# A change to a kernel

A Trainium2 kernel in raw Bass. Each change is traced through the code before it is run; then its result is given, and at the end why.

## The inputs

From the reference program:

~~~python
kernel_name = 'mk_adaln_ffn_d1_seqx_r8_1e8ca2'
~~~

The reference program's inputs, by name, type and shape:

~~~text
x: float32 [32, 32, 256]
itok_B_1_198: int32 [32]
L0_cond_weights: float32 [200, 32, 32]
L0_ffn_expert_bias: float32 [8]
L0_ffn_gate_w: float32 [8, 256]
L0_ffn_w1: float32 [8, 128, 256]
L0_ffn_w2: float32 [8, 256, 128]
L0_ffn_w3: float32 [8, 128, 256]
L0_ffn_sw1: float32 [128, 256]
L0_ffn_sw2: float32 [256, 128]
L0_ffn_sw3: float32 [128, 256]
~~~

## The kernel

This version passes the check below. Lines that stand in the diff are not repeated here, as marked.

~~~python
from contextlib import ExitStack
import concourse.bass as bass
# ... lines 3 to 8 stand in the diff
ACT = mybir.ActivationFunctionType
AX_X = mybir.AxisListType.X
P = 128
BATCH, CH, DIM = 32, 32, 256
KT = DIM // P
TOKENS = BATCH * CH
TILES = TOKENS // P
PER_TILE = P // CH
GROUPS = 2
GT = TOKENS // GROUPS
GTILES = TILES // GROUPS
EXPERTS = 8
# ... lines 21 to 28 stand in the diff
            return ctx.enter_context(nc.sbuf_tensor(name, shape, dt))
        def psum(name, shape):
            return ctx.enter_context(nc.psum_tensor(name, shape, F32))
        def sem(name):
            return ctx.enter_context(nc.semaphore(name))
        x_in = sb("x_in", [P, TILES, DIM])
        index_sb = sb("index_sb", [BATCH, 1], I32)
        cond_rows = sb("cond_rows", [BATCH, CH, CH])
# ... lines 37 to 44 stand in the diff
        xt_hi = sb("xt_hi", [P, KT, TOKENS], F32R)
        xt_lo = sb("xt_lo", [P, KT, TOKENS], F32R)
        w13_hi = [sb(f"w13_hi{i}", [P, W13], F32R) for i in range(2)]
        w13_lo = [sb(f"w13_lo{i}", [P, W13], F32R) for i in range(2)]
# ... lines 49 to 60 stand in the diff
        sa = [sb(f"sa{i}", [P, GT]) for i in range(2)]
        sbb = [sb(f"sb{i}", [P, GT]) for i in range(2)]
        silu = [sb(f"silu{i}", [P, GT]) for i in range(2)]
        hidden = [sb(f"hidden{i}", [P, GT]) for i in range(2)]
# ... lines 65 to 103 stand in the diff
        hidden_ready = sem("hidden_ready")
        hid_hi_ready = sem("hid_hi_ready")
        hid_lo_ready = sem("hid_lo_ready")
        summed = sem("summed")
        w13_hi_ready = sem("w13_hi_ready")
        w13_lo_ready = sem("w13_lo_ready")
        w2_hi_ready = sem("w2_hi_ready")
        w2_lo_ready = sem("w2_lo_ready")
# ... lines 112 to 137 stand in the diff
                    sp.dma_start(out[:, m, g * GT:(g + 1) * GT],
                                 result[:, m, g * GT:(g + 1) * GT]).then_inc(out_stored, 16)
            sp.wait_ge(out_stored, 16 * GROUPS * KT)
        @block.gpsimd
        def _(pool):
            pool.wait_ge(index_loaded, 16)
# ... lines 144 to 359 stand in the diff
                        if m == 0 and i == 2:
                            pe.wait_ge(hid_lo_ready, n + 1)
# ... lines 362 to 388 stand in the diff
    import concourse.bacc as bacc
    from concourse.bass_utils import run_bass_kernel_spmd
    x = np.asarray(x)
    x_tiles = x.reshape(TILES, P, DIM).transpose(1, 0, 2)
    residual = x.reshape(TOKENS, KT, P).transpose(2, 1, 0)
    def turned(w, sw):
        return np.concatenate([np.asarray(sw)[None], np.asarray(w)]).transpose(2, 0, 1)
    def halves(w):
        return w.reshape(KT, P, EXPERTS + 1, 1, HID).transpose(1, 2, 0, 3, 4)
    w13 = np.concatenate([halves(turned(L0_ffn_w1, L0_ffn_sw1)), halves(turned(L0_ffn_w3, L0_ffn_sw3))], axis=3)
    w2 = turned(L0_ffn_w2, L0_ffn_sw2)
    weights = np.concatenate([w13.reshape(P, EXPERTS + 1, W13), w2], axis=2)
    gate = np.asarray(L0_ffn_gate_w).T.reshape(KT, P, EXPERTS).transpose(1, 0, 2)
    arrays = {
        "x": x_tiles,
        "index": np.asarray(itok_B_1_198).reshape(BATCH, 1),
        "cond_w": np.asarray(L0_cond_weights).reshape(-1, CH * CH),
        "bias": np.asarray(L0_ffn_expert_bias),
        "gate": gate,
        "weights": weights,
        "residual": residual,
    }
    arrays = {name: np.ascontiguousarray(a) for name, a in arrays.items()}
    nc = bacc.Bacc("TRN2", target_bir_lowering=False, num_devices=1)
    args = [nc.dram_tensor(name, a.shape, mybir.dt.from_np(a.dtype), kind="ExternalInput").ap()
            for name, a in arrays.items()]
    scratch = nc.dram_tensor("scratch", (EXPERTS * TILES, P), F32, kind="Internal").ap()
    out = nc.dram_tensor("out", (P, KT, TOKENS), F32, kind="ExternalOutput").ap()
    adaln_ffn_kernel(nc, *args, scratch, out)
    got = run_bass_kernel_spmd(nc, [arrays], core_ids=[0]).results[0]["out"]
    return got.transpose(2, 1, 0).reshape(BATCH, CH, DIM)
~~~

## The check

Each version is built for the chip and then run in the instruction-level simulator with its race detector on. The run must end, and the outputs must be finite and agree with the reference within bounds. A version can fail by a data race, a semaphore race, a deadlock, NaN or inf, wrong values, a read of memory that it has not written, or a refusal by the build. The simulator fills memory that was never written with NaN and refuses most reads of bytes that still belong to an earlier tile. The race detector takes semaphore waits and drains, with what follows from them, as order. Queue order serves between TensorE's matmuls and transposes, except in the row-tile case below; on another engine it does not order a compute instruction's write after an earlier compute instruction's read, whatever the distance. It also counts as data races, when nothing orders them, two engines on one PSUM bank and 32-partition quadrant, reads included; two matmuls from different row tiles of one tiling mode into one bank and quadrant; and two Pool instructions in which different Q7 cores both read or both write the same 16 partitions, the cores being counted from each operand's start partition. A wait on an engine's compute instruction covers its earlier compute instructions. Most reads of SBUF or PSUM bytes last written under another tensor's name are refused, padding included.

## Change 1, to the kernel above

~~~diff
--- before.py
+++ after.py
@@ -3,6 +3,7 @@
 from concourse import mybir
 F32 = mybir.dt.float32
 F32R = mybir.dt.float32r
+BF16 = mybir.dt.bfloat16
 I32 = mybir.dt.int32
 U32 = mybir.dt.uint32
 ALU = mybir.AluOpType
@@ -21,8 +22,9 @@
 HID = 128
 W13 = KT * 2 * HID
 WCOLS = W13 + DIM
-STEPS = GROUPS * (EXPERTS + 1)
+PAIRS = EXPERTS // 2
 HBUFS = 4
+WARM_UP = 20
 def adaln_ffn_kernel(nc, x, index, cond_w, bias, gate, weights, residual, scratch, out):
     with ExitStack() as ctx:
         def sb(name, shape, dt=F32):
@@ -37,8 +39,9 @@
         cond_turned = sb("cond_turned", [CH, CH, BATCH])
         cond_diag = sb("cond_diag", [P, TILES, P])
         gate_in = sb("gate_in", [P, KT, EXPERTS])
-        gate_hi = sb("gate_hi", [P, KT, EXPERTS], F32R)
-        gate_lo = sb("gate_lo", [P, KT, EXPERTS], F32R)
+        gate_hi = sb("gate_hi", [P, KT, P], F32R)
+        gate_lo = sb("gate_lo", [P, KT, P], F32R)
+        logit_t = sb("logit_t", [EXPERTS, TOKENS])
         bias_sb = sb("bias_sb", [P, EXPERTS])
         w_in = sb("w_in", [P, EXPERTS + 1, WCOLS])
         residual_sb = sb("residual_sb", [P, KT, TOKENS])
@@ -49,12 +52,24 @@
         w2_hi = [sb(f"w2_hi{i}", [P, DIM], F32R) for i in range(2)]
         w2_lo = [sb(f"w2_lo{i}", [P, DIM], F32R) for i in range(2)]
         identity = sb("identity", [P, P])
-        earlier = sb("earlier", [P, EXPERTS, EXPERTS])
         score = sb("score", [P, TILES, EXPERTS])
         biased = sb("biased", [P, TILES, EXPERTS])
-        above = sb("above", [P, TILES, EXPERTS, EXPERTS])
-        tied = sb("tied", [P, TILES, EXPERTS, EXPERTS])
-        rank = sb("rank", [P, TILES, EXPERTS])
+        top = sb("top", [P, TILES, 8])
+        within = sb("within", [P, TILES, EXPERTS])
+        second = sb("second", [P, TILES, EXPERTS])
+        second_count = sb("second_count", [P, TILES, EXPERTS])
+        both = sb("both", [P, TILES])
+        served = sb("served", [P, TILES, EXPERTS])
+        eights = sb("eights", [P, 1])
+        falling_i = sb("falling_i", [1, EXPERTS], I32)
+        falling = sb("falling", [1, EXPERTS])
+        count8 = sb("count8", [1, EXPERTS])
+        key = sb("key", [1, EXPERTS])
+        key_sorted = sb("key_sorted", [1, EXPERTS])
+        used = sb("used", [1, EXPERTS])
+        unkeyed = sb("unkeyed", [1, EXPERTS])
+        order = sb("order", [1, 2 * EXPERTS], I32)
+        pairs = sb("pairs", [1, 1], I32)
         chosen = sb("chosen", [P, EXPERTS, TILES])
         chosen_t = sb("chosen_t", [EXPERTS * TILES, P])
         scale = sb("scale", [P, EXPERTS, TOKENS])
@@ -65,39 +80,48 @@
         hid_hi = [sb(f"hid_hi{i}", [P, GT], F32R) for i in range(HBUFS)]
         hid_lo = [sb(f"hid_lo{i}", [P, GT], F32R) for i in range(HBUFS)]
         result = sb("result", [P, KT, TOKENS])
-        warm = sb("warm", [P, 1])
+        warm = sb("warm", [P, GT], BF16)
         a_ps = [psum(f"a_ps{i}", [P, GT]) for i in range(2)]
         b_ps = [psum(f"b_ps{i}", [P, GT]) for i in range(2)]
         out_ps = [[psum(f"out_ps{m}{g}", [P, GT]) for g in range(GROUPS)] for m in range(KT)]
+        logit_ps = (a_ps[1], b_ps[1])
         score_ps = a_ps[1][:, 0:TILES * EXPERTS]
         chosen_ps = b_ps[1][0:EXPERTS * TILES, 0:P]
+        count_ps = b_ps[1][0:1, P:P + TILES * EXPERTS]
         index_loaded = sem("index_loaded")
         x_loaded = [sem(f"x_loaded{g}") for g in range(GROUPS)]
         gate_loaded = sem("gate_loaded")
         shared_loaded = sem("shared_loaded")
         routed_loaded = sem("routed_loaded")
         residual_loaded = sem("residual_loaded")
+        gather_started = sem("gather_started")
         cond_gathered = sem("cond_gathered")
+        warm_zeroed = sem("warm_zeroed")
         diag_zeroed = sem("diag_zeroed")
         cond_turned_ready = sem("cond_turned_ready")
         diag_ready = sem("diag_ready")
-        identity_blank = sem("identity_blank")
+        constants_blank = sem("constants_blank")
         constants_ready = sem("constants_ready")
         mixed_ready = sem("mixed_ready")
         xt_hi_ready = sem("xt_hi_ready")
         xt_lo_ready = sem("xt_lo_ready")
         gate_hi_ready = sem("gate_hi_ready")
         gate_lo_ready = sem("gate_lo_ready")
-        gate_done = sem("gate_done")
+        logit_done = sem("logit_done")
+        logit_t_ready = sem("logit_t_ready")
+        logit_turned = sem("logit_turned")
         score_ready = sem("score_ready")
         routing = sem("routing")
+        served_ready = sem("served_ready")
         chosen_ready = sem("chosen_ready")
         chosen_turned = sem("chosen_turned")
+        counted = sem("counted")
+        ordering = sem("ordering")
+        order_ready = sem("order_ready")
         chosen_t_ready = sem("chosen_t_ready")
         scale_written = sem("scale_written")
         scale_loaded = sem("scale_loaded")
         ab_ready = sem("ab_ready")
-        ab_used = sem("ab_used")
         sa_ready = sem("sa_ready")
         sb_ready = sem("sb_ready")
         silu_ready = sem("silu_ready")
@@ -112,26 +136,40 @@
         result_ready = sem("result_ready")
         out_stored = sem("out_stored")
         block = ctx.enter_context(nc.Block())
+        def pairs_to_run(engine):
+            engine.wait_ge(order_ready, 2)
+            return engine.value_load(pairs[0:1, 0:1], min_val=1, max_val=PAIRS)
+        def expert_of(engine, turn):
+            at = turn - 1
+            cell = order[0:1, at:at + 1] if isinstance(at, int) else order[0:1, bass.ds(at, 1)]
+            return engine.value_load(cell, min_val=0, max_val=EXPERTS - 1)
         @block.sync
         def _(sp):
             sp.dma_start(index_sb[:], index).then_inc(index_loaded, 16)
-            for g in range(GROUPS):
-                sp.dma_start(x_in[:, g * GTILES:(g + 1) * GTILES, :],
-                             x[:, g * GTILES:(g + 1) * GTILES, :]).then_inc(x_loaded[g], 16)
+            sp.dma_start(x_in[:, 0:GTILES, :], x[:, 0:GTILES, :]).then_inc(x_loaded[0], 16)
+            sp.wait_ge(gather_started, 1)
+            sp.dma_start(x_in[:, GTILES:TILES, :], x[:, GTILES:TILES, :]).then_inc(x_loaded[1], 16)
             sp.dma_start(gate_in[:], gate).then_inc(gate_loaded, 16)
             sp.dma_start(bias_sb[:], bias.partition_broadcast(P)).then_inc(gate_loaded, 16)
             sp.dma_start(w_in[:, 0, :], weights[:, 0, :]).then_inc(shared_loaded, 16)
-            half = EXPERTS // 2
-            for e in (1, 1 + half):
-                sp.dma_start(w_in[:, e:e + half, :], weights[:, e:e + half, :]).then_inc(routed_loaded, 16)
+            for e in (1, 1 + PAIRS):
+                sp.dma_start(w_in[:, e:e + PAIRS, :], weights[:, e:e + PAIRS, :]).then_inc(routed_loaded, 16)
+            sp.dma_start(residual_sb[:], residual).then_inc(residual_loaded, 16)
             sp.wait_ge(chosen_t_ready, 1)
             sp.dma_start(scratch, chosen_t[:]).then_inc(scale_written, 16)
+            rows = scratch.rearrange("(e t) c -> e (t c)", e=EXPERTS)
+            def load_scale(turn, cell):
+                e = expert_of(sp, turn)
+                sp.dma_start(scale[:, cell, :], rows[bass.ds(e, 1), :].to_broadcast([P, TOKENS])).then_inc(scale_loaded, 16)
+            running = pairs_to_run(sp)
             sp.wait_ge(scale_written, 16)
-            row = scratch.rearrange("r c -> (r c)")
-            for e in (0, half):
-                sp.dma_start(scale[:, e:e + half, :].rearrange("p e t -> p (e t)"),
-                             row[e * TOKENS:(e + half) * TOKENS].partition_broadcast(P)).then_inc(scale_loaded, 16)
-            sp.dma_start(residual_sb[:], residual).then_inc(residual_loaded, 16)
+            for turn in (1, 2):
+                load_scale(turn, turn - 1)
+            with sp.Fori(1, PAIRS) as i:
+                with sp.If(running > i):
+                    sp.wait_ge(scale_loaded, i * 32)
+                    for k in (1, 2):
+                        load_scale(i * 2 + k, bass.ds(i * 2 + (k - 1), 1))
             for g in range(GROUPS):
                 for m in range(KT):
                     sp.wait_ge(result_ready, g * KT + m + 1)
@@ -144,216 +182,263 @@
             pool.indirect_dma_start(
                 out=cond_rows[:].rearrange("b c d -> b (c d)"), out_offset=None,
                 in_=cond_w, in_offset=bass.IndirectOffsetOnAxis(ap=index_sb[:].bitcast(U32), axis=0),
+                engine_sem=gather_started,
             ).then_inc(cond_gathered, 16)
-            pool.memset(identity[:], 0.0).then_inc(identity_blank, 1)
-            pool.memset(earlier[:], 1.0).then_inc(identity_blank, 1)
-            pool.wait_ge(identity_blank, 2)
+            pool.memset(identity[:], 0.0).then_inc(constants_blank, 1)
+            pool.memset(within[:], 1.0).then_inc(constants_blank, 1)
+            pool.memset(eights[:], 8.0).then_inc(constants_ready, 1)
+            pool.memset(order[:], 0).then_inc(constants_ready, 1)
+            pool.iota(falling_i[:], pattern=[[-1, EXPERTS]], base=EXPERTS - 1,
+                      channel_multiplier=0).then_inc(constants_ready, 1)
+            pool.wait_ge(constants_blank, 2)
             pool.affine_select(out=identity[:], in_=identity[:], compare_op=ALU.not_equal, fill=1.0,
                                base=0, pattern=[[-1, P]], channel_multiplier=1).then_inc(constants_ready, 1)
-            pool.affine_select(out=earlier[:], in_=earlier[:], compare_op=ALU.is_gt, fill=0.0,
-                               base=0, pattern=[[1, EXPERTS], [-1, EXPERTS]],
-                               channel_multiplier=0).then_inc(constants_ready, 1)
-            def w13_low(e, slot, source):
-                pool.wait_ge(w13_hi_ready, e + 1)
+            pool.memset(within[:, :, 0:1], 0.0).then_inc(constants_ready, 1)
+            def w13_low(turn, slot, source):
+                pool.wait_ge(w13_hi_ready, turn + 1)
                 pool.tensor_tensor(w13_lo[slot][:], w_in[:, source, 0:W13], w13_hi[slot][:].bitcast(F32),
                                    ALU.subtract).then_inc(w13_lo_ready, 1)
-            def w2_low(e, slot, source):
-                pool.wait_ge(w2_hi_ready, e + 1)
+            def w2_low(turn, slot, source):
+                pool.wait_ge(w2_hi_ready, turn + 1)
                 pool.tensor_tensor(w2_lo[slot][:], w_in[:, source, W13:WCOLS], w2_hi[slot][:].bitcast(F32),
                                    ALU.subtract).then_inc(w2_lo_ready, 1)
+            def pair(turn):
+                first, then, next_ = (expert_of(pool, turn + k) for k in range(3))
+                w13_low(turn + 1, 0, bass.ds(then + 1, 1))
+                w2_low(turn, 1, bass.ds(first + 1, 1))
+                w13_low(turn + 2, 1, bass.ds(next_ + 1, 1))
+                w2_low(turn + 1, 0, bass.ds(then + 1, 1))
             w13_low(0, 0, 0)
-            w13_low(1, 1, 1)
             w2_low(0, 0, 0)
-            with pool.Fori(0, EXPERTS // 2 - 1) as i:
-                for k in (1, 2):
-                    e = i * 2 + k
-                    w13_low(e + 1, (k + 1) % 2, bass.ds(e + 1, 1))
-                    w2_low(e, k % 2, bass.ds(e, 1))
-            w13_low(EXPERTS, 0, EXPERTS)
-            w2_low(EXPERTS - 1, 1, EXPERTS - 1)
-            w2_low(EXPERTS, 0, EXPERTS)
+            running = pairs_to_run(pool)
+            w13_low(1, 1, bass.ds(expert_of(pool, 1) + 1, 1))
+            pair(1)
+            with pool.Fori(1, PAIRS) as i:
+                with pool.If(running > i):
+                    pair(i * 2 + 1)
         @block.scalar
         def _(act):
-            def w13_high(e, slot, source, reuse=True):
-                if reuse:
-                    act.wait_ge(ab_ready, (e - 2) * 4 + 4)
+            def w13_high(slot, source):
                 act.copy(w13_hi[slot][:], w_in[:, source, 0:W13]).then_inc(w13_hi_ready, 1)
-            def w2_high(e, slot, source, reuse=True):
-                if reuse:
-                    act.wait_ge(summed, (e - 2) * 4 + 4)
+            def w2_high(slot, source):
                 act.copy(w2_hi[slot][:], w_in[:, source, W13:WCOLS]).then_inc(w2_hi_ready, 1)
-            def silu_step(n, k, reuse=True):
+            def silu_step(n, k):
                 act.wait_ge(sa_ready, n - 1)
                 act.wait_ge(hidden_ready, n - 1)
                 act.activation(silu[k % 2][:], sa[k % 2][:], ACT.Silu).then_inc(silu_ready, 1)
-            def high_step(n, k, reuse=True):
+            def high_step(n, k):
                 act.wait_ge(hidden_ready, n + 1)
-                if reuse:
-                    act.wait_ge(summed, (n - HBUFS) * 2 + 2)
                 act.copy(hid_hi[k % HBUFS][:], hidden[k % 2][:]).then_inc(hid_hi_ready, 1)
             act.wait_ge(gate_loaded, 32)
-            act.copy(gate_hi[:], gate_in[:]).then_inc(gate_hi_ready, 1)
+            act.wait_ge(gate_hi_ready, 1)
+            act.copy(gate_hi[:, :, 0:EXPERTS], gate_in[:]).then_inc(gate_hi_ready, 1)
             act.wait_ge(shared_loaded, 16)
-            w13_high(0, 0, 0, reuse=False)
+            w13_high(0, 0)
+            w2_high(0, 0)
             for g in range(GROUPS):
                 act.wait_ge(mixed_ready, g + 1)
                 for m in range(KT):
                     act.copy(xt_hi[:, m, g * GT:(g + 1) * GT], out_ps[m][g][:]).then_inc(xt_hi_ready, 1)
-            act.wait_ge(gate_done, 1)
+            for g in range(GROUPS):
+                act.wait_ge(logit_done, g + 1)
+                act.copy(logit_t[:, g * GT:(g + 1) * GT], logit_ps[g][0:EXPERTS, :]).then_inc(logit_t_ready, 1)
+            act.wait_ge(logit_turned, 1)
             act.activation(score[:].rearrange("p t e -> p (t e)"), score_ps, ACT.Sigmoid).then_inc(score_ready, 1)
-            for n in range(GROUPS):
-                act.wait_ge(ab_ready, 2 * n + 1)
-                act.activation(silu[n][:], a_ps[n][:], ACT.Silu).then_inc(silu_ready, 1)
-                if n == 0:
-                    act.wait_ge(routed_loaded, 32)
-                    w13_high(1, 1, 1, reuse=False)
-                else:
-                    w2_high(0, 0, 0, reuse=False)
-                high_step(n, n, reuse=False)
+            act.wait_ge(ab_ready, 1)
+            act.activation(silu[0][:], a_ps[0][:], ACT.Silu).then_inc(silu_ready, 1)
             act.wait_ge(chosen_turned, 1)
             act.copy(chosen_t[:], chosen_ps).then_inc(chosen_t_ready, 1)
-            def expert(e, k, source13, source2, last=False):
-                n = e * 2
-                silu_step(n, 2 * k)
-                if not last:
-                    w13_high(e + 1, (k + 1) % 2, source13)
-                high_step(n, 2 * k)
-                silu_step(n + 1, 2 * k + 1)
-                w2_high(e, k % 2, source2)
-                high_step(n + 1, 2 * k + 1)
-            silu_step(2, 2)
-            w13_high(2, 0, 2)
-            high_step(2, 2, reuse=False)
-            silu_step(3, 3)
-            w2_high(1, 1, 1, reuse=False)
-            high_step(3, 3, reuse=False)
-            with act.Fori(0, EXPERTS // 2 - 1) as i:
-                for k in (2, 3):
-                    e = i * 2 + k
-                    expert(e, k, bass.ds(e + 1, 1), bass.ds(e, 1))
-            expert(EXPERTS, EXPERTS, None, EXPERTS, last=True)
+            high_step(0, 0)
+            running = pairs_to_run(act)
+            act.wait_ge(routed_loaded, 32)
+            w13_high(1, bass.ds(expert_of(act, 1) + 1, 1))
+            act.wait_ge(ab_ready, 3)
+            act.activation(silu[1][:], a_ps[1][:], ACT.Silu).then_inc(silu_ready, 1)
+            high_step(1, 1)
+            def pair(turn):
+                first, then, next_ = (expert_of(act, turn + k) for k in range(3))
+                n = turn * 2
+                silu_step(n, 2)
+                w13_high(0, bass.ds(then + 1, 1))
+                high_step(n, 2)
+                silu_step(n + 1, 3)
+                w2_high(1, bass.ds(first + 1, 1))
+                high_step(n + 1, 3)
+                silu_step(n + 2, 4)
+                w13_high(1, bass.ds(next_ + 1, 1))
+                high_step(n + 2, 4)
+                silu_step(n + 3, 5)
+                w2_high(0, bass.ds(then + 1, 1))
+                high_step(n + 3, 5)
+            pair(1)
+            with act.Fori(1, PAIRS) as i:
+                with act.If(running > i):
+                    pair(i * 2 + 1)
         @block.vector
         def _(dve):
+            dve.memset(warm[:], 0.0).then_inc(warm_zeroed, 1)
             dve.memset(cond_diag[:], 0.0).then_inc(diag_zeroed, 1)
+            dve.memset(gate_hi[:].bitcast(F32), 0.0).then_inc(gate_hi_ready, 1)
+            dve.memset(gate_lo[:].bitcast(F32), 0.0).then_inc(gate_lo_ready, 1)
             dve.wait_ge(cond_gathered, 16)
             dve.transpose(cond_turned[:], cond_rows[:].rearrange("b c d -> b d c")).then_inc(cond_turned_ready, 1)
             dve.wait_ge(cond_turned_ready, 1)
             dve.wait_ge(diag_zeroed, 1)
-            for j in range(PER_TILE):
-                dve.tensor_copy(cond_diag[j * CH:(j + 1) * CH, :, j * CH:(j + 1) * CH],
-                                cond_turned[:].rearrange("c d (i j) -> c i d j", j=PER_TILE)[:, :, :, j]
-                                ).then_inc(diag_ready, 1)
-            dve.wait_ge(gate_hi_ready, 1)
-            dve.tensor_tensor(gate_lo[:], gate_in[:], gate_hi[:].bitcast(F32), ALU.subtract).then_inc(gate_lo_ready, 1)
+            turned = cond_turned[:].rearrange("c d (i j) -> c i d j", j=PER_TILE)
+            for g in range(GROUPS):
+                tiles = slice(g * GTILES, (g + 1) * GTILES)
+                for j in range(PER_TILE):
+                    dve.tensor_copy(cond_diag[j * CH:(j + 1) * CH, tiles, j * CH:(j + 1) * CH],
+                                    turned[:, tiles, :, j]).then_inc(diag_ready, 1)
+            dve.wait_ge(gate_hi_ready, 2)
+            dve.wait_ge(gate_lo_ready, 1)
+            dve.tensor_tensor(gate_lo[:, :, 0:EXPERTS], gate_in[:], gate_hi[:, :, 0:EXPERTS].bitcast(F32),
+                              ALU.subtract).then_inc(gate_lo_ready, 1)
+            dve.wait_ge(constants_ready, 5)
+            dve.tensor_copy(falling[:], falling_i[:]).then_inc(ordering, 1)
             for g in range(GROUPS):
                 for m in range(KT):
                     dve.wait_ge(xt_hi_ready, g * KT + m + 1)
                     dve.tensor_tensor(xt_lo[:, m, g * GT:(g + 1) * GT], out_ps[m][g][:],
                                       xt_hi[:, m, g * GT:(g + 1) * GT].bitcast(F32),
                                       ALU.subtract).then_inc(xt_lo_ready, 1)
+            steps = [0]
+            def then(instruction, done=None):
+                steps[0] += 1
+                instruction.then_inc(routing, 1)
+                dve.wait_ge(routing, steps[0])
+            grid = [P, TILES, EXPERTS]
+            highest, runner = top[:, :, 0:1], top[:, :, 1:2]
+            dve.wait_ge(score_ready, 1)
+            then(dve.tensor_tensor(biased[:], score[:],
+                                   bias_sb[:].rearrange("p (o e) -> p o e", o=1).to_broadcast(grid), ALU.add))
+            for t in range(TILES):
+                last = dve.max(top[:, t, :], biased[:, t, :])
+            then(last)
+            dve.tensor_tensor(second[:], biased[:], runner.to_broadcast(grid), ALU.is_equal).then_inc(routing, 1)
+            dve.tensor_tensor(both[:].rearrange("p (t o) -> p t o", o=1), highest, runner,
+                              ALU.is_equal).then_inc(routing, 1)
+            dve.tensor_tensor(served[:], biased[:], runner.to_broadcast(grid), ALU.is_gt).then_inc(routing, 1)
+            steps[0] += 3
+            dve.wait_ge(routing, steps[0])
+            then(dve.tensor_tensor_scan(second_count[:].rearrange("p t e -> p (t e)"),
+                                        within[:].rearrange("p t e -> p (t e)"),
+                                        second[:].rearrange("p t e -> p (t e)"), 0.0, ALU.mult, ALU.add))
+            then(dve.scalar_tensor_tensor(out=second_count[:], in0=second_count[:], scalar=-1.0,
+                                          in1=both[:].rearrange("p (t o) -> p t o", o=1).to_broadcast(grid),
+                                          op0=ALU.add, op1=ALU.is_le))
+            then(dve.tensor_tensor(second[:], second[:], second_count[:], ALU.mult))
+            dve.tensor_tensor(served[:], served[:], second[:], ALU.add).then_inc(served_ready, 1)
+            dve.wait_ge(served_ready, 1)
+            dve.tensor_tensor(chosen[:].rearrange("p e t -> p t e"), served[:], score[:],
+                              ALU.mult).then_inc(chosen_ready, 1)
+            def shared(n):
+                dve.wait_ge(ab_ready, 2 * n + 2)
+                dve.wait_ge(silu_ready, n + 1)
+                dve.tensor_tensor(hidden[n][:], silu[n][:], b_ps[n][:], ALU.mult).then_inc(hidden_ready, 1)
             def low_step(n, k):
                 dve.wait_ge(hid_hi_ready, n + 1)
                 dve.tensor_tensor(hid_lo[k % HBUFS][:], hidden[k % 2][:], hid_hi[k % HBUFS][:].bitcast(F32),
                                   ALU.subtract).then_inc(hid_lo_ready, 1)
-            dve.wait_ge(score_ready, 1)
-            dve.tensor_tensor(biased[:], score[:],
-                              bias_sb[:].rearrange("p (o e) -> p o e", o=1).to_broadcast([P, TILES, EXPERTS]),
-                              ALU.add).then_inc(routing, 1)
-            dve.wait_ge(routing, 1)
-            other = biased[:].rearrange("p t (o e) -> p t o e", o=1).to_broadcast([P, TILES, EXPERTS, EXPERTS])
-            own = biased[:].rearrange("p t (e o) -> p t e o", o=1).to_broadcast([P, TILES, EXPERTS, EXPERTS])
-            dve.tensor_tensor(above[:], other, own, ALU.is_gt).then_inc(routing, 1)
-            dve.tensor_tensor(tied[:], other, own, ALU.is_equal).then_inc(routing, 1)
-            dve.wait_ge(constants_ready, 2)
-            dve.wait_ge(routing, 3)
-            dve.tensor_tensor(tied[:], tied[:],
-                              earlier[:].rearrange("p (o e) f -> p o e f", o=1)
-                              .to_broadcast([P, TILES, EXPERTS, EXPERTS]), ALU.mult).then_inc(routing, 1)
-            dve.wait_ge(routing, 4)
-            dve.tensor_tensor(above[:], above[:], tied[:], ALU.add).then_inc(routing, 1)
-            dve.wait_ge(routing, 5)
-            dve.tensor_reduce(rank[:], above[:], AX_X, ALU.add).then_inc(routing, 1)
-            dve.wait_ge(routing, 6)
-            dve.scalar_tensor_tensor(out=chosen[:].rearrange("p e t -> p t e"), in0=rank[:], scalar=2.0,
-                                     in1=score[:], op0=ALU.is_lt, op1=ALU.mult).then_inc(chosen_ready, 1)
-            for n in range(GROUPS):
-                dve.wait_ge(ab_ready, 2 * n + 2)
-                dve.wait_ge(silu_ready, n + 1)
-                dve.tensor_tensor(hidden[n][:], silu[n][:], b_ps[n][:], ALU.mult).then_inc(hidden_ready, 1)
-                low_step(n, n)
-            def step(n, k, e, first=False):
-                g = k % 2
-                span = scale[:, e, g * GT:(g + 1) * GT]
-                if len(span.shape) == 3:
-                    span = span.rearrange("p o t -> p (o t)")
+            dve.wait_ge(counted, 1)
+            dve.tensor_reduce(count8[:], count_ps.rearrange("o (t e) -> o e t", e=EXPERTS), AX_X,
+                              ALU.add).then_inc(ordering, 1)
+            dve.wait_ge(ordering, 2)
+            dve.scalar_tensor_tensor(out=key[:], in0=count8[:], scalar=8.0, in1=falling[:],
+                                     op0=ALU.min, op1=ALU.add).then_inc(ordering, 1)
+            dve.wait_ge(ordering, 3)
+            dve.max(key_sorted[:], key[:]).then_inc(ordering, 1)
+            dve.wait_ge(ordering, 4)
+            dve.tensor_scalar(used[:], key_sorted[:], 7.5, None, ALU.is_gt).then_inc(ordering, 1)
+            dve.tensor_scalar(unkeyed[:], key_sorted[:], -1.0, 7.0, ALU.mult, ALU.add).then_inc(ordering, 1)
+            dve.wait_ge(ordering, 6)
+            dve.scalar_tensor_tensor(out=order[:, 0:EXPERTS], in0=used[:], scalar=8.0, in1=unkeyed[:],
+                                     op0=ALU.mult, op1=ALU.add).then_inc(order_ready, 1)
+            dve.tensor_reduce(count8[:, 0:1], used[:].rearrange("o (i k) -> o k i", k=2)[:, 0, :], AX_X,
+                              ALU.add).then_inc(ordering, 1)
+            dve.wait_ge(ordering, 7)
+            dve.tensor_copy(pairs[:], count8[:, 0:1]).then_inc(order_ready, 1)
+            shared(0)
+            low_step(0, 0)
+            shared(1)
+            running = pairs_to_run(dve)
+            def step(n, k, span, first=False):
                 dve.wait_ge(ab_ready, n * 2 + 1)
                 dve.wait_ge(silu_ready, n - 1)
                 dve.tensor_tensor(sa[k % 2][:], a_ps[k % 2][:], span, ALU.mult).then_inc(sa_ready, 1)
                 dve.wait_ge(ab_ready, n * 2 + 2)
                 dve.tensor_tensor(sbb[k % 2][:], b_ps[k % 2][:], span, ALU.mult).then_inc(sb_ready, 1)
-                if not first:
-                    low_step(n - 1, k - 1)
+                low_step(n - 1, k - 1)
                 dve.wait_ge(silu_ready, n + 1)
                 dve.wait_ge(sb_ready, n - 1)
                 dve.wait_ge(hid_hi_ready, n - 1)
                 dve.tensor_tensor(hidden[k % 2][:], silu[k % 2][:], sbb[k % 2][:],
                                   ALU.mult).then_inc(hidden_ready, 1)
             dve.wait_ge(scale_loaded, 32)
-            step(2, 2, 0, first=True)
-            step(3, 3, 0)
-            with dve.Fori(0, EXPERTS // 2 - 1) as i:
-                for k in range(4, 8):
-                    step(i * 4 + k, k, bass.ds(i * 2 + (k // 2 - 1), 1))
-            for n in (STEPS - 2, STEPS - 1):
-                step(n, n, EXPERTS - 1)
-            low_step(STEPS - 1, STEPS - 1)
+            for n in range(2, 6):
+                step(n, n, scale[:, n // 2 - 1, n % 2 * GT:(n % 2 + 1) * GT])
+            with dve.Fori(1, PAIRS) as i:
+                with dve.If(running > i):
+                    dve.wait_ge(scale_loaded, i * 32 + 32)
+                    for k in range(2, 6):
+                        span = scale[:, bass.ds(i * 2 + (k // 2 - 1), 1), k % 2 * GT:(k % 2 + 1) * GT]
+                        step(i * 4 + k, k, span.rearrange("p o t -> p (o t)"))
+            n = running * 4
+            low_step(n + 1, 1)
             dve.wait_ge(residual_loaded, 16)
             for g in range(GROUPS):
                 for m in range(KT):
-                    dve.wait_ge(summed, 2 * (STEPS - 2 + g) + m + 1)
+                    dve.wait_ge(summed, n * 2 + (2 * g + m + 1))
                     dve.tensor_tensor(result[:, m, g * GT:(g + 1) * GT], out_ps[m][g][:],
                                       residual_sb[:, m, g * GT:(g + 1) * GT], ALU.add).then_inc(result_ready, 1)
         @block.tensor
         def _(pe):
-            pe.wait_ge(diag_ready, PER_TILE)
+            pe.wait_ge(warm_zeroed, 1)
+            for _ in range(WARM_UP):
+                pe.matmul(a_ps[0][:], warm[:, 0:P], warm[:], start=True, stop=True)
             for g in range(GROUPS):
                 pe.wait_ge(x_loaded[g], 16)
+                pe.wait_ge(diag_ready, PER_TILE * (g + 1))
                 for t in range(g * GTILES, (g + 1) * GTILES):
                     for m in range(KT):
                         col = (t - g * GTILES) * P
                         last = pe.matmul(out_ps[m][g][:, col:col + P], x_in[:, t, m * P:(m + 1) * P],
                                          cond_diag[:, t, :], start=True, stop=True)
                 last.then_inc(mixed_ready, 1)
-            pe.wait_ge(gate_lo_ready, 1)
+            pe.wait_ge(gate_hi_ready, 2)
+            pe.wait_ge(gate_lo_ready, 2)
             for g in range(GROUPS):
                 pe.wait_ge(xt_hi_ready, KT * (g + 1))
                 pe.wait_ge(xt_lo_ready, KT * (g + 1))
-                for t in range(g * GTILES, (g + 1) * GTILES):
-                    passes = [(xv, gv, m) for m in range(KT)
-                              for xv, gv in ((xt_hi, gate_hi), (xt_hi, gate_lo), (xt_lo, gate_hi))]
-                    for i, (xv, gv, m) in enumerate(passes):
-                        last = pe.matmul(score_ps[:, t * EXPERTS:(t + 1) * EXPERTS], xv[:, m, t * P:(t + 1) * P],
-                                         gv[:, m, :], start=(i == 0), stop=(i == len(passes) - 1))
-            last.then_inc(gate_done, 1)
-            def up_step(n, k, e, slot):
+                passes = [(gv, xv, m) for gv, xv in ((gate_hi, xt_hi), (gate_lo, xt_hi), (gate_hi, xt_lo))
+                          for m in range(KT)]
+                for i, (gv, xv, m) in enumerate(passes):
+                    last = pe.matmul(logit_ps[g][:], gv[:, m, :], xv[:, m, g * GT:(g + 1) * GT],
+                                     start=(i == 0), stop=(i == len(passes) - 1))
+                last.then_inc(logit_done, 1)
+            pe.wait_ge(constants_ready, 5)
+            pe.wait_ge(logit_t_ready, GROUPS)
+            for t in range(TILES):
+                last = pe.transpose(score_ps[:, t * EXPERTS:(t + 1) * EXPERTS], logit_t[:, t * P:(t + 1) * P],
+                                    identity[0:EXPERTS, 0:EXPERTS])
+            last.then_inc(logit_turned, 1)
+            def up_step(turn, k, slot):
                 g = k % 2
-                if k >= 2:
-                    pe.wait_ge(hidden_ready if k < 4 else sb_ready, n - 1 if k < 4 else n - 3)
                 if g == 0:
-                    pe.wait_ge(w13_hi_ready, e + 1)
-                    pe.wait_ge(w13_lo_ready, e + 1)
+                    pe.wait_ge(w13_hi_ready, turn + 1)
+                    pe.wait_ge(w13_lo_ready, turn + 1)
                 for which, bank in enumerate((a_ps[k % 2], b_ps[k % 2])):
                     for m in range(KT):
                         col = (m * 2 + which) * HID
-                        for i, (wv, xv) in enumerate(((w13_hi[slot], xt_hi), (w13_hi[slot], xt_lo), (w13_lo[slot], xt_hi))):
-                            last = pe.matmul(bank[:], wv[:, col:col + HID], xv[:, m, g * GT:(g + 1) * GT],
+                        for i, (wv, xv) in enumerate(((w13_hi, xt_hi), (w13_hi, xt_lo), (w13_lo, xt_hi))):
+                            last = pe.matmul(bank[:], wv[slot][:, col:col + HID], xv[:, m, g * GT:(g + 1) * GT],
                                              start=(m == 0 and i == 0), stop=(m == KT - 1 and i == 2))
                     last.then_inc(ab_ready, 1)
-            def down_step(n, k, e, slot, first=False, final=False):
+            def down_step(turn, n, k, slot, first=False, final=False):
                 g = k % 2
                 if g == 0:
-                    pe.wait_ge(w2_hi_ready, e + 1)
-                    pe.wait_ge(w2_lo_ready, e + 1)
+                    pe.wait_ge(w2_hi_ready, turn + 1)
+                    pe.wait_ge(w2_lo_ready, turn + 1)
                 pe.wait_ge(hid_hi_ready, n + 1)
                 for m in range(KT):
                     for i, (wv, hv) in enumerate(((w2_hi, hid_hi), (w2_lo, hid_hi), (w2_hi, hid_lo))):
@@ -362,27 +447,35 @@
                         last = pe.matmul(out_ps[m][g][:], wv[slot][:, m * P:(m + 1) * P], hv[k % HBUFS][:],
                                          start=first and i == 0, stop=final and i == 2, skip_group_check=True)
                     last.then_inc(summed, 1)
-            up_step(0, 0, 0, 0)
-            pe.wait_ge(score_ready, 1)
-            up_step(1, 1, 0, 0)
-            pe.wait_ge(hidden_ready, 2)
+            up_step(0, 0, 0)
+            pe.wait_ge(served_ready, 1)
+            pe.matmul(count_ps, eights[:], served[:].rearrange("p t e -> p (t e)"), start=True,
+                      stop=True).then_inc(counted, 1)
             pe.wait_ge(chosen_ready, 1)
-            pe.wait_ge(constants_ready, 2)
             pe.transpose(chosen_ps, chosen[:].rearrange("p e t -> p (e t)"), identity[:]).then_inc(chosen_turned, 1)
-            up_step(2, 2, 1, 1)
-            down_step(0, 0, 0, 0, first=True)
             pe.wait_ge(chosen_t_ready, 1)
-            up_step(3, 3, 1, 1)
-            down_step(1, 1, 0, 0, first=True)
-            with pe.Fori(0, EXPERTS // 2 - 1) as i:
-                for k in range(4, 8):
-                    up_step(i * 4 + k, k, i * 2 + k // 2, (k // 2) % 2)
-                    down_step(i * 4 + (k - 2), k - 2, i * 2 + (k // 2 - 1), (k // 2 - 1) % 2)
-            for n in (STEPS - 2, STEPS - 1):
-                up_step(n, n, EXPERTS, 0)
-                down_step(n - 2, n - 2, EXPERTS - 1, 1)
-            for n in (STEPS - 2, STEPS - 1):
-                down_step(n, n, EXPERTS, 0, final=True)
+            pe.wait_ge(ordering, 2)
+            up_step(0, 1, 0)
+            for k in (0, 1):
+                down_step(0, k, k, 0, first=True)
+            running = pairs_to_run(pe)
+            for n in (2, 3):
+                up_step(1, n, 1)
+            for n in (4, 5):
+                pe.wait_ge(sb_ready, n - 3)
+                up_step(2, n, 0)
+                down_step(1, n - 2, n - 2, 1)
+            with pe.Fori(1, PAIRS) as i:
+                with pe.If(running > i):
+                    turn = i * 2 + 1
+                    for k in range(2, 6):
+                        n = i * 4 + k
+                        pe.wait_ge(sb_ready, n - 3)
+                        up_step(turn + (k // 2 - 1), k, k // 2 % 2)
+                        down_step(turn + (k // 2 - 2), n - 2, k - 2, (k // 2 - 1) % 2)
+            n = running * 4
+            for g in range(GROUPS):
+                down_step(running * 2, n + g, g, 0, final=True)
 def kernel(x, itok_B_1_198, L0_cond_weights, L0_ffn_expert_bias, L0_ffn_gate_w, L0_ffn_w1, L0_ffn_w2, L0_ffn_w3,
            L0_ffn_sw1, L0_ffn_sw2, L0_ffn_sw3):
     import numpy as np
~~~

### Trace

1. The hunks in order.
- Constants: `BF16`, `PAIRS`=4 and `WARM_UP` come in; `STEPS` goes.
- Buffers: `gate_hi/lo` grow to 128 columns; `logit_t`, `top`, `within`, `second`, `served`, `order`, `pairs` and others are new; `above`, `tied` and `rank` go.
- PSUM: `logit_ps`, `score_ps`, `chosen_ps` and `count_ps` are views of `a_ps[1]` and `b_ps[1]`.
- Semaphores: `ab_used` goes; `served_ready`, `counted`, `ordering`, `order_ready`, `logit_*` and others arrive.
- SP: x is split around `gather_started`, and scale rows are loaded per turn.
- Pool: new constants, and the low parts are indexed by `order`.
- Act: the reuse waits go and `pair` arrives.
- DVE: routing by `max`, expert ordering, a changed prologue and a dynamic loop.
- PE: warm-up, turned gate, count matmul, reordered prologue, dynamic loop.

2. Gate path. Does anything read the padding of `gate_hi` unwritten? DVE memsets the whole buffer (`gate_hi_ready` 1), act waits for 1 before copying 8 columns, and PE waits for 2. `gate_lo` follows the same pattern, with PE waiting for 2. `logit_ps[g]` has 128 written rows, of which act copies 8. The score transposes into `a_ps[1]` wait for `logit_t_ready` 2, so act's reads are complete. These accesses are ordered.

3. Removed reuse waits on act. Is `w13_hi[0]` rewritten while turn 0 is being read? `silu_step(2, 2)` waits `sa_ready` 1, from a DVE op that waited `ab_ready` 5, which is the first bank of up-step 2. PE matmuls complete in program order per the Trainium skill (TensorE), so ups 0 and 1 are over. In a middle trip, turn 3, `w2_high(1, ...)` follows `sa_ready` 6, hence `ab_ready` 15 from up 7, and downs 2 and 3 precede that on PE. `hid_hi[2]` at n=6 likewise follows down 2. DVE's own reads of `hid_hi` are covered because `hidden_ready` 7 comes after `low_step(5)`. The removed waits are implied by others.

4. DVE same-engine reuse. `hidden[k % 2]` is written after `low_step(n-2)` read it; `sb_ready` >= n-1 waits on this step's own `sbb` op, which comes after that read. `sbb` itself is rewritten after `hidden(n-2)`, which step n-1's `sb_ready` wait covered. These hold.

5. Ordering arithmetic. `count8` capped at 8 plus a falling 7..0 gives distinct keys from 0 to 15. Keys above 7.5 are used experts, and `used*8 + (7 - key)` recovers the index: key 15 gives 0 and key 8 gives 7. For unused experts with a partial count under 8, counts are whole, so a count of 3 could mix keys; `matmul(count_ps, eights, served)` multiplies by 8.0, so each non-zero count is at least 8 and the cap is exact. The first `tensor_reduce` over tiles then gives 0 or at least 8. Values hold.

6. PSUM bank `b_ps[1]`. [128, 512] fp32 is 2 KiB per partition, one bank. `count_ps` is partition 0, columns 128 to 191. `chosen_ps` is partitions 0 to 63, columns 0 to 127. They share the bank and quadrant 0. PE issues the count matmul with `.then_inc(counted, 1)`, then `pe.wait_ge(chosen_ready, 1)`, then `pe.transpose(chosen_ps, ...)`. DVE issues the `chosen` op with `.then_inc(chosen_ready, 1)`, then `dve.wait_ge(counted, 1)`, then `dve.tensor_reduce(count8[:], count_ps...)`.
Does anything order the transpose and the reduce? The reduce waits only for the count matmul. The transpose waits only for `chosen`, which precedes the reduce on DVE. The reduce's own increment takes `ordering` to 2 (`falling` gave 1), and `pe.wait_ge(ordering, 2)` stands after the transpose, before `up_step(0, 1, 0)`. It guards the up-step alone. So PE may write quadrant 0 of this bank while DVE reads it, in different columns. The Trainium skill on PSUM says disjoint columns of one bank and quadrant still collide, giving an error and wrong reads; the check counts it as a data race.

7. The same bank with act. `act.copy(chosen_t[:], chosen_ps)` waits for `chosen_turned` and reads partitions 0 to 63. It has no wait on `ordering`, so act's read and the DVE reduce are also unordered in quadrant 0. A read against a read counts too.

8. PE prologue. Do the waits advance? PE runs up 0 (`ab_ready` 2), up 1 (4), then down 0 and down 1, and only then up 2. Down 1 has `pe.wait_ge(hid_lo_ready, n + 1)` with n=1, so it needs 2. DVE prologue: `shared(0)`, `low_step(0, 0)`, `shared(1)`; the second low part lies inside `step(2, ...)` after `dve.wait_ge(ab_ready, n * 2 + 1)`, which needs 5. That fifth increment comes from up 2, behind down 1. `first=False` no longer guards anything. PE waits for DVE and DVE waits for PE: a hang on every schedule, later in the run.

9. Remaining places. SP's `load_scale` for turns 1 and 2 follows `scale_written` 16, and the loop waits i*32 before the next loads, so each count is complete. `order` is zeroed by Pool before `constants_ready` 5, which DVE awaits. `expert_of(turn + 2)` on the last pair reads index 8, which Pool zeroed and nobody rewrites, so expert 0 is harmless there.

10. Weighing. Two faults stand. The bank conflict between the `chosen_ps` transpose and the reduce of `count_ps` lies in routing and is unordered on every schedule, so a detector that follows waits meets it as those instructions run. The cycle at down 1 comes afterwards, since PE must first pass the transpose and `ordering` 2. The forecast is a data race on bank `b_ps[1]`, with the hang as the next most likely report.

Verdict before the run: it fails with a data race (chance of passing: 2 in 100).

### Result

The version failed with a data race.

~~~text
PsumBankConflict: PSUM bank conflict (core 0): DVE READ(b_ps1) and the earlier PE WRITE(b_ps1) both use PSUM bank 3, partitions 0-31, and nothing orders them: the earlier instruction is PE instruction #70 and engine DVE is only synchronized with PE instructions through #69.
Prior Instruction I-1032 :  PE Matmult wait:S[chosen_ready]>=1 out=[dt.float32@b_ps1_set:[[512, 64], [1, 128]]] in=[dt.float32@identity_set:[[128, 128], [1, 128]], dt.float32@chosen_set:[[64, 128], [1, 64]]] start_tensor_calc=True stop_tensor_calc=True is_transpose=True tile_size=(128, 64) tile_position=(0, 0)  update:S[chosen_turned]++1
Current Instruction I-717 : DVE TensorReduce wait:S[counted]>=1 out=[dt.float32@count8_set:[[8, 1], [1, 8]]] in=[dt.float32@b_ps1_set+128:[[512, 1], [1, 8], [8, 8]]] op=AluOpType.add axis=AxisListType.X  update:S[ordering]++1
~~~

## Trying a fix

Step 6 found this fault: PE instruction #70 is the `chosen_ps` transpose, while the reduce waits only for `counted`, PE #69. Moving `pe.wait_ge(ordering, 2)` before the transpose orders it and act's read of step 7. Step 8's cycle is mended too: DVE runs `low_step(1, 1)` early and step 2 skips it.

~~~diff
--- before.py
+++ after.py
@@ -362,4 +362,5 @@
             low_step(0, 0)
             shared(1)
+            low_step(1, 1)
             running = pairs_to_run(dve)
             def step(n, k, span, first=False):
@@ -369,5 +370,6 @@
                 dve.wait_ge(ab_ready, n * 2 + 2)
                 dve.tensor_tensor(sbb[k % 2][:], b_ps[k % 2][:], span, ALU.mult).then_inc(sb_ready, 1)
-                low_step(n - 1, k - 1)
+                if not first:
+                    low_step(n - 1, k - 1)
                 dve.wait_ge(silu_ready, n + 1)
                 dve.wait_ge(sb_ready, n - 1)
@@ -377,5 +379,5 @@
             dve.wait_ge(scale_loaded, 32)
             for n in range(2, 6):
-                step(n, n, scale[:, n // 2 - 1, n % 2 * GT:(n % 2 + 1) * GT])
+                step(n, n, scale[:, n // 2 - 1, n % 2 * GT:(n % 2 + 1) * GT], first=n == 2)
             with dve.Fori(1, PAIRS) as i:
                 with dve.If(running > i):
@@ -453,7 +455,7 @@
                       stop=True).then_inc(counted, 1)
             pe.wait_ge(chosen_ready, 1)
+            pe.wait_ge(ordering, 2)
             pe.transpose(chosen_ps, chosen[:].rearrange("p e t -> p (e t)"), identity[:]).then_inc(chosen_turned, 1)
             pe.wait_ge(chosen_t_ready, 1)
-            pe.wait_ge(ordering, 2)
             up_step(0, 1, 0)
             for k in (0, 1):
~~~

The count matmul precedes the moved wait, so the reduce can run and raise `ordering` to 2; transpose and act's copy then follow it. `low_step(1, 1)` needs `hid_hi_ready` 2, which follows `shared(1)` and up-step 1, so down 1 gets `hid_lo_ready` 2. Step 2 skips its copy, keeping one increment per step. The remaining risk is an unseen fault in the dynamic loops or scale loads, never reached so far; the counts recounted there agree. Chance of passing: 85 in 100.

The patched version passed the check.

The run confirms that the two edits together pass; neither was run alone, and the patched version was not run on a chip. By the code the moved wait cures the race, and the early `low_step(1, 1)` breaks the cycle. The transpose gives up its overlap with the reduce. `up_step(0, 1, 0)` stood behind `ordering` 2 already. The dynamic loops stay as the change wrote them, and the code shows no further place to mend.

## Why change 1 failed

The deciding rule, stated in the check and on the Trainium skill's PSUM page, goes by bank and quadrant, not by address: disjoint columns do not separate two engines. Before the change no counts were read from this bank. DVE's only read of it ahead of the transpose was for `hidden[1]`, and the transpose stood behind `pe.wait_ge(hidden_ready, 2)`.

A chip is exposed too: the skill page measures `PSUM_COLLISION` with wrong reads when such accesses overlap. Whether these two would overlap in time is not run.

The trace in hindsight. The forecast was right. Step 6 decided it: it placed both views in one bank and quadrant and showed that `pe.wait_ge(ordering, 2)` comes after the transpose.

The result settles the transpose-against-reduce pair. Step 7's act copy against the reduce is not named by the message.

Step 8's hang was never reached by a run of the failing version. By the code it is real. Before the change the prologue ran `low_step(n, n)` for both groups.

To carry over. When a small result is put beside another in one PSUM bank, check that each engine's access, read or write, is ordered against every other engine's access to that bank and quadrant, even at disjoint columns. When PE steps in a prologue are reordered, recount which later step supplies the increment that each wait needs.
